# A change to a kernel

A Trainium2 kernel in raw Bass. Each change is traced through the code before it is run; then its result is given, and at the end why.

## The inputs

From the reference program:

~~~python
kernel_name = 'mk_conv_preact_d2_conv_nchw128_fa776f'
_drawn_inputs = setup_inputs
def setup_inputs(seed: int = 0):
    np.random.seed(seed)
    _w = jnp.asarray
    def _rec_inputs():
        import jax
        import jax.numpy as jnp
        _gk = jax.random.key(seed)
        x = -0.0003929 + 0.9999 * jax.random.normal(jax.random.fold_in(_gk, 1), (8, 128, 128, 128), jnp.float32)
        return x
    x = _rec_inputs()
    def _L0_conv_setup():
        import jax, jax.numpy as jnp
        import numpy as np
        HEADS = 4
        DIM_HEAD = 32
        DIM = 128
        HIDDEN = HEADS * DIM_HEAD
        key = jax.random.key(seed)
        k1, k2, k3, k4 = jax.random.split(key, 4)
        B, C, H, W = (8, DIM, 128, 128)
        x = jax.random.normal(k1, (B, C, H, W), dtype=jnp.float32)
        w_qkv = jax.random.normal(k2, (3 * HIDDEN, DIM), dtype=jnp.float32) * (1.0 / np.sqrt(DIM))
        w_out = jax.random.normal(k3, (DIM, HIDDEN), dtype=jnp.float32) * (1.0 / np.sqrt(HIDDEN))
        b_out = jax.random.normal(k4, (DIM,), dtype=jnp.float32) * 0.01
        return {'x': x, 'w_qkv': w_qkv, 'w_out': w_out, 'b_out': b_out}
    _L0_conv_all = _L0_conv_setup()
    _L0_conv_in = {k: v for k, v in _L0_conv_all.items() if k in ('w_qkv', 'w_out', 'b_out', )}
    del _L0_conv_all
    def _L1_conv_setup():
        import jax, jax.numpy as jnp
        import numpy as np
        K = 3
        OUT = 128
        PAD = K // 2
        key = jax.random.key(seed)
        k1, k2 = jax.random.split(key)
        x = jax.random.normal(k1, (32, 128, 56, 56), dtype=jnp.float32)
        weight = jax.random.normal(k2, (K * K * OUT, 128), dtype=jnp.float32) * 0.05
        return {'x': x, 'weight': weight}
    _L1_conv_all = _L1_conv_setup()
    _L1_conv_in = {k: v for k, v in _L1_conv_all.items() if k in ('weight', )}
    del _L1_conv_all
    return {
        "x": x,
        "L0_conv_w_qkv": _L0_conv_in["w_qkv"],
        "L0_conv_w_out": _L0_conv_in["w_out"],
        "L0_conv_b_out": _L0_conv_in["b_out"],
        "L1_conv_weight": _L1_conv_in["weight"],
    }
def setup_inputs(seed=0):
    import zlib
    import numpy as np
    out = dict(_drawn_inputs(seed))
    spreads = {}
    factors = {'L0_conv_b_out': 6.295}
    for name, (base, spread) in spreads.items():
        noise = np.random.default_rng([zlib.crc32(name.encode()), seed]).standard_normal(out[name].shape)
        drawn = base * np.exp(spread * noise) if base else spread * noise
        out[name] = jnp.asarray(drawn.astype(out[name].dtype))
    for name, factor in factors.items():
        out[name] = (out[name] * factor).astype(out[name].dtype)
    return out
~~~

## The kernel

This version passes the check below. Parts that the changes do not touch are left out, as marked.

~~~python
from contextlib import ExitStack
import numpy as np
import concourse.bass as bass
import concourse.mybir as mybir
IMAGES, CH, HEIGHT, WIDTH = 8, 128, 128, 128
PIXELS = HEIGHT * WIDTH
# ... lines 7 to 12 stand in the diff
TILES = PIXELS // CHUNK
SUB = CHUNK // 128
LOADS = 8
# ... lines 16 to 28 stand in the diff
        return [("stats", j) for j in range(6 * tile, 6 * tile + 6)]
    if macro == 1:
        return [[("stats", j) for j in range(24, 32)] + [("gather",)],
                [("mean",), ("variance",), ("rest",)],
# ... lines 33 to 39 stand in the diff
                [("project", j) for j in range(21, 27)],
# ... lines 41 to 47 stand in the diff
    with ctx:
        def sb(name, shape, dt=f32):
            return ctx.enter_context(nc.sbuf_tensor(name, shape, dt))
        def ps(name, shape):
            return ctx.enter_context(nc.psum_tensor(name, shape, f32))
        def sem(name):
# ... lines 54 to 66 stand in the diff
        e_chunk = sb("e_chunk", [CH, 2, CHUNK])
        et = sb("et", [128, 2, SUB, CH])
# ... lines 69 to 72 left out
        wk_raw = sb("wk_raw", [CH, CH])
        wv_sb = sb("wv_sb", [CH, CH])
# ... lines 75 to 80 stand in the diff
        wk_hi = sb("wk_hi", [CH, CH], f32r)
        wk_lo = sb("wk_lo", [CH, CH], f32r)
        chain_sb = sb("chain_sb", [CH, CH])
        a_full = sb("a_full", [CH, CH])
        a_hi = sb("a_hi", [CH, CH], f32r)
# ... lines 86 to 92 stand in the diff
        rstd = sb("rstd", [CH, 2])
        minus_half = sb("minus_half", [CH, 1])
        b_sb = sb("b_sb", [CH, 1])
        x1_bias = sb("x1_bias", [CH, 1])
        out_bias = sb("out_bias", [CH, 1])
        denom_inv = sb("denom_inv", [CH, 1])
        conv_ps = ps("conv_ps", [CH, 2, CHUNK])
# ... lines 100 to 104 left out
        mean_ps, var_ps, mat_ps = small_ps[:, 0:1], small_ps[:, 4:5], small_ps[:, 128:128 + CH]
        weights_loaded = sem("weights_loaded")
        constants_set = sem("constants_set")
        x_loaded = [sem(f"x_loaded{g}") for g in range(LOADS)]
        stage_free = [sem(f"stage_free{s}") for s in range(2)]
        moments_ready = sem("moments_ready")
        mean_done = sem("mean_done")
        shift_ready = sem("shift_ready")
# ... lines 113 to 115 left out
        rstd_ready = sem("rstd_ready")
# ... lines 117 to 133 left out
        a_ready = sem("a_ready")
        proj_hi_ready = sem("proj_hi_ready")
# ... lines 136 to 157 stand in the diff
            def step(q, conv, attend):
                def macro(i):
                    macro_step(i, q, conv, attend)
                if attend:
# ... lines 162 to 182 left out
                return [("attend", j, 2 * tile), ("attend", j + 1, 2 * tile + 1)]
# ... lines 184 to 188 left out
        def _(sp):
            def load(q, g):
                sp.dma_start(x_img[:, g * PER_LOAD * CHUNK:(g + 1) * PER_LOAD * CHUNK],
                             x[q, :, g * PER_LOAD * CHUNK:(g + 1) * PER_LOAD * CHUNK]).then_inc(x_loaded[g], 16)
            def reload(q, g):
# ... lines 194 to 201 stand in the diff
                    store(p, 2 * v + 1, 1)
            for g in range(LOADS):
# ... lines 204 to 206 left out
            def late(p, reloading):
# ... lines 208 to 217 left out
            for p in (IMAGES - 2, IMAGES - 1):
                early_stores(p, 12)
                late(p, False)
            for s in range(2):
                sp.wait_ge(stage_free[s], 16 * (IMAGES * STORES // 2 + 1))
        @block.tensor
        def _(pe):
            def three(ps_out, w_hi, w_lo, m_hi, m_lo, start, stop):
# ... lines 226 to 258 stand in the diff
                      True, True).then_inc(key_done, 1)
            def turn_x(q, j, slot):
                pe.wait_ge(xc_ready, TILES * q + j + 1)
                if not (isinstance(j, int) and j == 0):
                    pe.wait_ge(xt_ready, TILES * q + j)
                for s in range(SUB):
                    last = pe.transpose(xt_ps[:, s * 128:(s + 1) * 128], xc[:, slot, s * 128:(s + 1) * 128], ident[:, :])
                last.then_inc(xt_done, 1)
            def turn_e(q, j, slot):
# ... lines 268 to 270 left out
                for s in range(SUB):
                    last = pe.transpose(et_ps[:, s * 128:(s + 1) * 128], e_chunk[:, slot, s * 128:(s + 1) * 128], ident[:, :])
                last.then_inc(et_done, 1)
            def gram_product(q, j, slot):
# ... lines 275 to 277 left out
                for s in range(SUB):
                    last = pe.matmul(gram_ps[:, 0:GRAM], et[:, slot, s, :], xt[:, slot, s, :],
                                     start=(s == 0), stop=(s == SUB - 1))
                last.then_inc(gram_done, 1)
            def chain(q, n):
                pe.wait_ge(chain_in, CHAIN * q + n + 1)
                if n == 0:
                    last = pe.transpose(mat_ps, gram[:, ONES:ONES + CH], ident[:, :])
                elif n == 1:
                    last = pe.matmul(mat_ps, wv_sb[:, :], chain_sb[:, :], start=True, stop=True)
                elif n == 2:
                    last = pe.matmul(mat_ps, chain_sb[:, :], wo_sb[:, :], start=True, stop=True)
                else:
                    last = pe.matmul(mat_ps, wq_sb[:, :], chain_sb[:, :], start=True, stop=True)
                last.then_inc(chain_out, 1)
# ... lines 293 to 300 left out
            def macro_step(i, q, conv, attend):
                for tile in range(4):
                    work = [w for w in work_of(i, tile, attend) if w[0] not in ("stats", "gather")]
                    norm = 0 if isinstance(i, int) and i < MACROS - 1 else 1
                    parts = max(1, len(work))
                    for part in range(parts):
                        w = work[part] if work else ("rest",)
                        if w[0] == "attend":
                            j, slot = w[1], w[2] % 2
# ... lines 310 to 319 left out
                        elif w == ("first", 0):
# ... lines 321 to 323 left out
                        elif w == ("first", 1):
                            key(q, 1, 1)
# ... lines 326 to 332 stand in the diff
                            pe.wait_ge(moments_ready, 2 * q + norm + 1)
                            pe.matmul(mean_ps, gmat[:, :], moments[:, norm, 0:1], start=True, stop=True).then_inc(mean_done, 1)
# ... lines 335 to 347 stand in the diff
            def exp_chunk(q, j, k):
                act.wait_ge(max_ready, TILES * q + j + 1)
                act.activation(e_chunk[:, k % 2, :], proj_ps[:, k % 2, :], ACT.Exp, bias=neg_max[:, k % 4:k % 4 + 1],
                               scale=-1.0).then_inc(exp_ready, 1)
                act.activation(alpha[:, k % 4:k % 4 + 1], neg_max[:, (k - 1) % 4:(k - 1) % 4 + 1], ACT.Exp,
                               bias=neg_max[:, k % 4:k % 4 + 1], scale=-1.0).then_inc(alpha_ready, 1)
            def key_hi(q, j, slot):
# ... lines 355 to 357 left out
                act.activation(xs_hi[:, slot, :], xc[:, slot, :], ACT.Identity).then_inc(key_hi_ready, 1)
            def take_xt(q, j, slot):
                act.wait_ge(xt_done, TILES * q + j + 1)
                act.activation(xt[:, slot, :, ONES:GRAM], blocks(xt_ps[:, :]), ACT.Identity).then_inc(xt_ready, 1)
            def proj_hi(q, j):
# ... lines 363 to 365 left out
                    act.wait_ge(key_done, TILES * q + TILES - 1 + j)
                act.activation(xs_hi[:, j % 2, :], x_chunk(j), ACT.Identity, bias=shift[:, 0:1]).then_inc(proj_hi_ready, 1)
# ... lines 368 to 416 stand in the diff
                                take_xt(q, j + 1, (k + 1) % 2)
# ... lines 418 to 421 left out
                        elif w[0] == "scale":
# ... lines 423 to 430 left out
                        elif w == ("chain", 0):
                            proj_hi(q, 0)
                            proj_hi(q, 1)
                        elif w[0] == "project":
                            take_x1(q, conv, w[1])
                            if more(w[1], 2):
# ... lines 437 to 461 stand in the diff
            steps = [0]
            def settle(q, instruction):
                steps[0] += 1
                instruction.then_inc(dve_settled, 1)
                dve.wait_ge(dve_settled, DVE_STEPS * q + steps[0])
            def group_norm(q, norm, stage):
                n = 2 * q + norm + 1
                if stage == "gather":
                    if norm == 0:
# ... lines 471 to 473 left out
                    dve.bn_aggr(moments[:, norm, :], stats[:, :]).then_inc(moments_ready, 1)
# ... lines 475 to 481 stand in the diff
                                             op0=ALU.mult, op1=ALU.add).then_inc(var_in_ready, 1)
                else:
                    dve.wait_ge(var_done, n)
                    dve.tensor_scalar(var_eps[:, norm:norm + 1], var_ps, EPS, None, ALU.add).then_inc(var_eps_ready, 1)
            def centre(q, j, slot):
                if not (isinstance(j, int) and j < 2):
                    dve.wait_ge(xt_done, TILES * q + j - 1)
                dve.tensor_scalar(xc[:, slot, :], x_chunk(j), shift[:, 0:1], None, ALU.add).then_inc(xc_ready, 1)
            def running_max(q, j, k):
# ... lines 491 to 493 left out
                dve.tensor_scalar(e_chunk[:, k % 2, :], proj_ps[:, k % 2, :], 1.0, neg_max[:, (k - 1) % 4:(k - 1) % 4 + 1],
                                  ALU.mult, ALU.min, accum_out=neg_max[:, k % 4:k % 4 + 1]).then_inc(max_ready, 1)
            def key_lo(q, j, slot):
                dve.wait_ge(key_hi_ready, TILES * q + j + 1)
                dve.tensor_tensor(xs_lo[:, slot, :], xc[:, slot, :], xs_hi[:, slot, :].bitcast(f32),
                                  ALU.subtract).then_inc(key_lo_ready, 1)
            def take_et(q, j, slot):
                dve.wait_ge(et_done, TILES * q + j + 1)
                dve.tensor_copy(et[:, slot, :, :], blocks(et_ps[:, :])).then_inc(et_ready, 1)
            def add_gram(q, j, k):
# ... lines 504 to 506 left out
                dve.scalar_tensor_tensor(out=gram[:, :], in0=gram[:, :], scalar=alpha[:, k % 4:k % 4 + 1],
                                         in1=gram_ps[:, 0:GRAM], op0=ALU.mult, op1=ALU.add).then_inc(gram_added, 1)
            def proj_lo(q, j):
                dve.wait_ge(proj_hi_ready, TILES * q + j + 1)
# ... lines 511 to 528 stand in the diff
                dve.wait_ge(rstd_ready, 2 * q + 1)
                settle(q, dve.tensor_scalar(wk_tmp[:, :], wk_raw[:, :], rstd[:, 0:1], -1.0, ALU.mult, ALU.mult))
                settle(q, dve.tensor_copy(wk_hi[:, :], wk_tmp[:, :]))
                dve.tensor_tensor(wk_lo[:, :], wk_tmp[:, :], wk_hi[:, :].bitcast(f32), ALU.subtract).then_inc(wk_ready, 1)
                key_lo(q, 0, 0)
                key_lo(q, 1, 1)
            def chain(q, n):
                if n == 0:
                    dve.wait_ge(gram_added, (TILES + 1) * (q + 1))
# ... lines 538 to 553 stand in the diff
                                                       in1=ident[:, :], op0=ALU.mult, op1=ALU.add))
# ... lines 555 to 576 stand in the diff
                                dve.wait_ge(x_loaded[j // PER_LOAD], 16 * (q + 1))
                            ins = dve.bn_stats(stats[:, 6 * j:6 * j + 6], x_chunk(j))
                            if j == TILES - 1:
                                settle(q, ins)
                        elif w[0] in ("gather", "mean", "variance"):
# ... lines 582 to 593 left out
                        elif w[0] == "attend":
# ... lines 595 to 601 left out
                            if more(j, 1):
# ... lines 603 to 608 stand in the diff
                            if more(j, 2):
                                proj_lo(q, j + 2)
                            dve.wait_ge(x1_ready, TILES * q + j + 1)
                            ins = dve.bn_stats(stats[:, 6 * j:6 * j + 6], x1_chunk(j))
                            if j == TILES - 1:
# ... lines 614 to 648 stand in the diff
            def rstd_of(q, norm):
# ... lines 650 to 665 stand in the diff
    x = np.asarray(x)
# ... lines 667 to 672 stand in the diff
        "w_value": np.ascontiguousarray(w_qkv[2 * CH:3 * CH].T),
# ... lines 674 to 685 stand in the diff
    result = run_bass_kernel_spmd(nc, [{f"in_{n}": arrays[n] for n in _ORDER}], core_ids=[0])
    return result.results[0]["out"].reshape(x.shape)
~~~

## The check

Each version is built for the chip and then run in the instruction-level simulator with its race detector on. The run must end, and the outputs must be finite and agree with the reference within bounds. A version can fail by a data race, a semaphore race, a deadlock, NaN or inf, wrong values, a read of memory that it has not written, or a refusal by the build. The simulator fills memory that was never written with NaN and refuses most reads of bytes that still belong to an earlier tile. The race detector takes semaphore waits and drains, with what follows from them, as order. Queue order serves between TensorE's matmuls and transposes, except in the row-tile case below; on another engine it does not order a compute instruction's write after an earlier compute instruction's read, whatever the distance. It also counts as data races, when nothing orders them, two engines on one PSUM bank and 32-partition quadrant, reads included; two matmuls from different row tiles of one tiling mode into one bank and quadrant; and two Pool instructions in which different Q7 cores both read or both write the same 16 partitions, the cores being counted from each operand's start partition. A wait on an engine's compute instruction covers its earlier compute instructions. Most reads of SBUF or PSUM bytes last written under another tensor's name are refused, padding included.

## Change 1, to the kernel above

~~~diff
--- before.py
+++ after.py
@@ -7,6 +7,7 @@
 GROUPS = 32
 HEADS = 4
 TAPS = 9
+KSIZE = 3
 EPS = 1e-5
 CHUNK = 512
 ROWS = CHUNK // WIDTH
@@ -16,13 +17,18 @@
 PER_LOAD = TILES // LOADS
 STORES = TILES // 2
 MACROS = TILES // 4
-RING = 4 * ROWS + 2
+CT = 2 * CHUNK
+CTILES = PIXELS // CT
+PAIRS = CT // (2 * WIDTH)
+UNITS = 4
+M1, M2, M0, M3 = range(UNITS)
 PADDED = WIDTH + 2
+COLUMNS = (0, 2, 1)
 ONES = 1
 GRAM = ONES + CH
 HUGE = 3.0e38
-CENTRE = TAPS // 2
-W_PIECES = [[3], [0, 1, 2], [5, 6, 7, 8], [CENTRE]]
+W_PIECES = [(M1, 0, 1), (M1, 1, 2), (M1, 2, 3), (M2, 0, 2), (M2, 2, 3), (M0, 0, 3), (M3, 0, 3)]
+OUT_BIAS_AT = 2
 CHAIN = 4
 def attention_work(macro, tile):
     if macro == 0:
@@ -33,7 +39,7 @@
                 [("scale",)],
                 [("first", 0), ("first", 1), ("first", 2)]][tile]
     if macro == 6:
-        return [("chain", n) for n in range(CHAIN)] + [("rest",)] if tile == 0 else \
+        return [("rest",)] + [("chain", n) for n in range(CHAIN)] + [("rest",)] if tile == 0 else \
                [("project", j) for j in range(5 * tile - 5, 5 * tile)]
     if macro == 7:
         return [[("project", j) for j in range(15, 21)],
@@ -41,7 +47,7 @@
                 [("project", j) for j in range(27, 32)],
                 [("mean",), ("variance",), ("rest",)]][tile]
 ATTEND = range(2, 6)
-def build(nc, x, w_key, w_value, w_query, w_out, b_out, w_conv, identity, group_mean, head_mask, out):
+def build(nc, x, w_key, w_value, w_query, w_out, b_out, w_top, w_middle, w_bottom, identity, group_mean, head_mask, out):
     f32, f32r = mybir.dt.float32, mybir.dt.float32r
     ALU, ACT = mybir.AluOpType, mybir.ActivationFunctionType
     ctx = ExitStack()
@@ -54,13 +60,16 @@
             return ctx.enter_context(nc.semaphore(name))
         x_img = sb("x_img", [CH, PIXELS])
         x1_img = sb("x1_img", [CH, PIXELS])
-        ring_hi = sb("ring_hi", [CH, RING, PADDED], f32r)
-        ring_lo = sb("ring_lo", [CH, RING, PADDED], f32r)
-        wc_raw = sb("wc_raw", [CH, TAPS * CH])
-        wc_mid = sb("wc_mid", [CH, CH])
-        wc_hi = sb("wc_hi", [CH, TAPS * CH], f32r)
-        wc_lo = sb("wc_lo", [CH, TAPS * CH], f32r)
-        out_stage = sb("out_stage", [CH, 2, 2 * CHUNK])
+        t_rows = sb("t_rows", [CH, UNITS, PAIRS, WIDTH])
+        win_hi = sb("win_hi", [CH, UNITS, PAIRS, PADDED], f32r)
+        win_lo = sb("win_lo", [CH, UNITS, PAIRS, PADDED], f32r)
+        wc_raw = sb("wc_raw", [CH, UNITS, KSIZE * CH])
+        wc_g1 = sb("wc_g1", [CH, KSIZE * CH])
+        wc_mid = sb("wc_mid", [CH, 2, CH])
+        wc_hi = sb("wc_hi", [CH, UNITS, KSIZE * CH], f32r)
+        wc_lo = sb("wc_lo", [CH, UNITS, KSIZE * CH], f32r)
+        m1_sb = sb("m1_sb", [CH, CHUNK])
+        out_stage = sb("out_stage", [CH, 2, CT])
         xc = sb("xc", [CH, 2, CHUNK])
         xs_hi = sb("xs_hi", [CH, 2, CHUNK], f32r)
         xs_lo = sb("xs_lo", [CH, 2, CHUNK], f32r)
@@ -75,6 +84,7 @@
         wq_sb = sb("wq_sb", [CH, CH])
         wo_sb = sb("wo_sb", [CH, CH])
         ident = sb("ident", [CH, CH])
+        half_ident = sb("half_ident", [CH, CH])
         gmat = sb("gmat", [CH, CH])
         mask = sb("mask", [CH, CH])
         wk_tmp = sb("wk_tmp", [CH, CH])
@@ -86,7 +96,9 @@
         a_lo = sb("a_lo", [CH, CH], f32r)
         stats = sb("stats", [CH, TILES * 6])
         moments = sb("moments", [CH, 2, 2])
-        shift = sb("shift", [CH, 2])
+        shift = sb("shift", [CH, 1])
+        x1_shift2 = sb("x1_shift2", [CH, 1])
+        x1_mean = sb("x1_mean", [CH, 1])
         dev = sb("dev", [CH, 2])
         var_in = sb("var_in", [CH, 2])
         var_eps = sb("var_eps", [CH, 2])
@@ -136,22 +148,43 @@
         proj_lo_ready = sem("proj_lo_ready")
         proj_done = sem("proj_done")
         x1_ready = sem("x1_ready")
-        ring_hi_ready = sem("ring_hi_ready")
-        ring_lo_ready = sem("ring_lo_ready")
+        rows_made = sem("rows_made")
+        win_hi_ready = sem("win_hi_ready")
+        win_lo_ready = sem("win_lo_ready")
         wc_mid_ready = sem("wc_mid_ready")
         wc_hi_ready = sem("wc_hi_ready")
         wc_lo_ready = sem("wc_lo_ready")
-        conv_done = sem("conv_done")
-        conv_taken = sem("conv_taken")
+        unit_done = sem("unit_done")
+        m1_taken = sem("m1_taken")
+        m2_taken = sem("m2_taken")
+        y_made = sem("y_made")
         out_bias_ready = sem("out_bias_ready")
+        weights_combined = sem("weights_combined")
         dve_settled = sem("dve_settled")
-        DVE_STEPS = 10
+        DVE_STEPS = 9
         def x_chunk(j):
             return x_img[:, bass.ds(j * CHUNK, CHUNK)]
         def x1_chunk(j):
             return x1_img[:, bass.ds(j * CHUNK, CHUNK)]
         def rows(ap):
             return ap.rearrange("c (r w) -> c r w", w=WIDTH)
+        def row_pairs(start, pairs=PAIRS):
+            return x1_img[:, bass.ds(start, 2 * pairs * WIDTH)].rearrange("c (p two w) -> c two p w", two=2, w=WIDTH)
+        def stage_rows(slot, which):
+            return out_stage[:, slot, :].rearrange("c (p two w) -> c two p w", two=2, w=WIDTH)[:, which]
+        def next_units(i, tile, last_round):
+            t = 2 * i + tile // 2
+            if tile % 2 == 0:
+                return [(t, M0), (t, M3)]
+            if last_round and tile == 3:
+                return []
+            return [(t + 1, M1), (t + 1, M2)]
+        def places(work):
+            if not work or work[0][0] == "stats":
+                return (0, 0), 0
+            return {2: ((0, 0), 1), 3: ((0, 0), 2), 5: ((1, 2), 3), 6: ((1, 2), 3)}.get(len(work), ((0, 0), 0))
+        def known(t, value):
+            return isinstance(t, int) and t == value
         def blocks(ap):
             return ap.rearrange("n (s c) -> n s c", c=CH)
         def image_steps(engine, macro_step, transition):
@@ -194,8 +227,8 @@
                 sp.wait_ge(proj_lo_ready, TILES * (q - 1) + PER_LOAD * (g + 1))
                 load(q, g)
             def store(p, u, slot):
-                sp.wait_ge(conv_taken, TILES * p + 2 * u + 2)
-                sp.dma_start(out[p, :, bass.ds(u * 2 * CHUNK, 2 * CHUNK)], out_stage[:, slot, :]).then_inc(stage_free[slot], 16)
+                sp.wait_ge(y_made, 2 * CTILES * p + 2 * u + 2)
+                sp.dma_start(out[p, :, bass.ds(u * CT, CT)], out_stage[:, slot, :]).then_inc(stage_free[slot], 16)
             def early_stores(p, count):
                 with sp.Fori(0, count // 2) as v:
                     store(p, 2 * v, 0)
@@ -226,33 +259,32 @@
                 pe.matmul(ps_out, w_hi, m_hi, start=start, stop=False)
                 pe.matmul(ps_out, w_hi, m_lo, start=False, stop=False)
                 return pe.matmul(ps_out, w_lo, m_hi, start=False, stop=stop)
-            def conv_taps(p, i, tile, part, parts):
-                taps = [tap for piece in W_PIECES for tap in piece]
-                t = 4 * i + tile
-                first_tile = isinstance(i, int) and t == 0
-                last_tile = isinstance(i, int) and t == TILES - 1
-                if part == 0:
-                    pe.wait_ge(ring_lo_ready, TILES * p + t + (1 if last_tile else 2))
-                    if not isinstance(i, int) or t > 1:
-                        pe.wait_ge(conv_taken, TILES * p + t - 1)
-                    elif t == 1:
-                        pe.wait_ge(out_bias_ready, p + 1)
-                lo, hi = TAPS * part // parts, TAPS * (part + 1) // parts
-                for n in range(lo, hi):
-                    tap = taps[n]
-                    dy, dx = tap // 3, tap % 3
-                    if first_tile:
-                        for k, piece in enumerate(W_PIECES):
-                            if piece[0] == tap:
-                                pe.wait_ge(wc_lo_ready, len(W_PIECES) * p + k + 1)
-                    w = slice(tap * CH, (tap + 1) * CH)
-                    r0 = 1 if first_tile and dy == 0 else 0
-                    r1 = ROWS - 1 if last_tile and dy == 2 else ROWS
-                    window = (slice(None), slice(ROWS * tile + dy + r0, ROWS * tile + dy + r1), slice(dx, dx + WIDTH))
-                    last = three(rows(conv_ps[:, tile % 2, :])[:, r0:r1, :], wc_hi[:, w], wc_lo[:, w],
-                                 ring_hi[window], ring_lo[window], n == 0, n == TAPS - 1)
-                if part == parts - 1:
-                    last.then_inc(conv_done, 1)
+            def conv_part(p, i, tile, part, parts):
+                t = 2 * i + tile // 2
+                first = M1 if tile % 2 == 0 else M0
+                entries = [(unit, c) for unit in (first, first + 1) for c in range(KSIZE)]
+                for unit, c in entries[len(entries) * part // parts:len(entries) * (part + 1) // parts]:
+                    if c == 0:
+                        pe.wait_ge(win_lo_ready, UNITS * (CTILES * p + t) + unit + 1)
+                        if unit == M0:
+                            pe.wait_ge(m1_taken, CTILES * p + t + 1)
+                        elif unit == M3:
+                            pe.wait_ge(m2_taken, CTILES * p + t + 1)
+                        elif not known(t, 0):
+                            pe.wait_ge(y_made, 2 * (CTILES * p + t - 1) + unit - M1 + 1)
+                        elif unit == M2:
+                            pe.wait_ge(out_bias_ready, p + 1)
+                    if known(t, 0):
+                        for n, (piece_unit, c0, _) in enumerate(W_PIECES):
+                            if (piece_unit, c0) == (unit, c):
+                                pe.wait_ge(wc_lo_ready, len(W_PIECES) * p + n + 1)
+                    w = slice(c * CH, (c + 1) * CH)
+                    dx = COLUMNS[c]
+                    last = three(rows(conv_ps[:, unit % 2, :]), wc_hi[:, unit, w], wc_lo[:, unit, w],
+                                 win_hi[:, unit, :, dx:dx + WIDTH], win_lo[:, unit, :, dx:dx + WIDTH],
+                                 c == 0, c == KSIZE - 1)
+                    if c == KSIZE - 1:
+                        last.then_inc(unit_done, 1)
             def key(q, j, slot):
                 pe.wait_ge(key_lo_ready, TILES * q + j + 1)
                 three(proj_ps[:, slot, :], wk_hi[:, :], wk_lo[:, :], xs_hi[:, slot, :], xs_lo[:, slot, :],
@@ -326,7 +358,7 @@
                         elif w == ("first", 2):
                             turn_e(q, 0, 0)
                         if conv:
-                            conv_taps(q - 1, i, tile, part, parts)
+                            conv_part(q - 1, i, tile, part, parts)
                         if w[0] == "attend":
                             gram_product(q, w[1], w[2] % 2)
                         elif w[0] == "mean":
@@ -335,13 +367,14 @@
                         elif w[0] == "variance":
                             pe.wait_ge(var_in_ready, 2 * q + norm + 1)
                             pe.matmul(var_ps, gmat[:, :], var_in[:, norm:norm + 1], start=True, stop=True).then_inc(var_done, 1)
-            pe.wait_ge(weights_loaded, 16 * 9)
+            pe.wait_ge(weights_loaded, 16 * 11)
             pe.wait_ge(constants_set, 4)
             image_steps(pe, macro_step, lambda q, conv, attend: None)
         @block.scalar
         def _(act):
             for dst, src in ((ident, identity), (gmat, group_mean), (mask, head_mask), (wk_raw, w_key), (wv_sb, w_value),
-                             (wq_sb, w_query), (wo_sb, w_out), (b_sb, b_out), (wc_raw, w_conv)):
+                             (wq_sb, w_query), (wo_sb, w_out), (b_sb, b_out), (wc_raw[:, M0, :], w_top), (wc_g1, w_middle),
+                             (wc_raw[:, M3, :], w_bottom)):
                 act.dma_start(dst[:, :], src).then_inc(weights_loaded, 16)
             for slot in range(2):
                 act.sem_inc(stage_free[slot], 16)
@@ -368,49 +401,32 @@
             def take_x1(q, conv, j):
                 act.wait_ge(proj_done, TILES * q + j + 1)
                 if conv:
-                    act.wait_ge(ring_lo_ready, TILES * (q - 1) + j + 1)
+                    act.wait_ge(rows_made, UNITS * (CTILES * (q - 1) + min((j + 1) // 2, CTILES - 1) + 1))
                 act.activation(x1_chunk(j), proj_ps[:, j % 2, :], ACT.Identity, bias=x1_bias[:, 0:1]).then_inc(x1_ready, 1)
-            def split_rows(p, t, tile, top, bottom, ring_fresh=False):
-                if not ring_fresh and (not isinstance(t, int) or t != 2):
-                    act.wait_ge(conv_done, TILES * p + t - 2)
-                src = rows(x1_chunk(t))
-                r0 = 1 + ROWS * tile
-                if top:
-                    act.activation(ring_hi[:, 0, 1:1 + WIDTH], src[:, ROWS - 1, :], ACT.Identity, bias=shift[:, 1:2])
-                if bottom:
-                    act.activation(ring_hi[:, RING - 1, 1:1 + WIDTH], src[:, 0, :], ACT.Identity, bias=shift[:, 1:2])
-                act.activation(ring_hi[:, r0:r0 + ROWS, 1:1 + WIDTH], src, ACT.Identity,
-                               bias=shift[:, 1:2]).then_inc(ring_hi_ready, 1)
-            def take_conv(p, i, tile):
-                t = 4 * i + tile
-                slot = (tile // 2) % 2
-                act.wait_ge(conv_done, TILES * p + t + 1)
-                if tile % 2 == 0:
-                    act.wait_ge(stage_free[slot], 16 * (MACROS * p + i + 1))
-                act.activation(out_stage[:, slot, (tile % 2) * CHUNK:(tile % 2 + 1) * CHUNK], conv_ps[:, tile % 2, :],
-                               ACT.Identity, bias=out_bias[:, 0:1]).then_inc(conv_taken, 1)
+            def window_hi(p, t, unit, fresh=False):
+                u = UNITS * (CTILES * p + t) + unit
+                act.wait_ge(rows_made, u + 1)
+                if not fresh:
+                    act.wait_ge(unit_done, u - UNITS + 1)
+                act.activation(win_hi[:, unit, :, 1:1 + WIDTH], t_rows[:, unit, :, :], ACT.Identity,
+                               bias=x1_shift2[:, 0:1] if unit == M1 else 0.0).then_inc(win_hi_ready, 1)
+            def take_m1(p, t):
+                act.wait_ge(unit_done, UNITS * (CTILES * p + t) + M1 + 1)
+                if not known(t, 0):
+                    act.wait_ge(m2_taken, CTILES * p + t)
+                act.activation(m1_sb[:, :], conv_ps[:, M1 % 2, :], ACT.Identity).then_inc(m1_taken, 1)
             def macro_step(i, q, conv, attend):
                 last_round = isinstance(i, int) and i == MACROS - 1
-                def finish_tile(tile):
-                    if tile > 0:
-                        take_conv(q - 1, i, tile - 1)
-                    elif not isinstance(i, int) or i > 0:
-                        take_conv(q - 1, i - 1, 3)
-                def split_ahead(tile):
-                    if not (last_round and tile >= 2):
-                        ahead = (tile + 2) % 4
-                        split_rows(q - 1, 4 * i + tile + 2, ahead, ahead == 3 and not last_round, ahead == 0)
                 for tile in range(4):
                     work = work_of(i, tile, attend)
-                    late = 1 if work and work[0][0] == "project" else 0
-                    if conv and not late:
-                        finish_tile(tile)
-                        split_ahead(tile)
-                    for n, w in enumerate(work):
-                        if conv and late and n == 1:
-                            finish_tile(tile)
-                        if conv and late and n == 2:
-                            split_ahead(tile)
+                    windows_at, middle_at = places(work)
+                    prepared = next_units(i, tile, last_round) if conv else []
+                    for n, w in enumerate(work or [("rest",)]):
+                        for (t, unit), at in zip(prepared, windows_at):
+                            if n == at:
+                                window_hi(q - 1, t, unit, fresh=known(t, 0))
+                        if conv and n == middle_at and tile % 2 == 0:
+                            take_m1(q - 1, 2 * i + tile // 2)
                         if w[0] == "attend":
                             j, k = w[1], w[2]
                             if more(j, 1):
@@ -437,25 +453,21 @@
                                 proj_hi(q, w[1] + 2)
             def transition(q, conv, attend):
                 if attend:
-                    act.wait_ge(shift_ready, 2 * q + 2)
-                    split_rows(q, 0, 0, False, False, ring_fresh=not conv)
-                    split_rows(q, 1, 1, False, False, ring_fresh=not conv)
+                    window_hi(q, 0, M1, fresh=not conv)
+                    window_hi(q, 0, M2, fresh=not conv)
                     act.wait_ge(rstd_ready, 2 * q + 2)
-                    if conv:
-                        act.wait_ge(conv_done, TILES * q)
-                    for k, piece in enumerate(W_PIECES):
-                        w = slice(piece[0] * CH, (piece[-1] + 1) * CH)
-                        if piece == [CENTRE]:
+                    for n, (unit, c0, c1) in enumerate(W_PIECES):
+                        w = slice(c0 * CH, c1 * CH)
+                        if conv:
+                            act.wait_ge(unit_done, UNITS * (CTILES * q - 1) + unit + 1)
+                        if unit in (M1, M2) and c0 == KSIZE - 1:
                             act.wait_ge(wc_mid_ready, q + 1)
-                            act.activation(wc_hi[:, w], wc_mid[:, :], ACT.Identity).then_inc(wc_hi_ready, 1)
+                            act.activation(wc_hi[:, unit, w], wc_mid[:, unit, :], ACT.Identity).then_inc(wc_hi_ready, 1)
                         else:
-                            act.activation(wc_hi[:, w], wc_raw[:, w], ACT.Identity, scale=rstd[:, 1:2]).then_inc(wc_hi_ready, 1)
-                if conv:
-                    take_conv(q - 1, MACROS - 1, 3)
-                if attend:
-                    act.wait_ge(out_bias_ready, q + 1)
+                            act.activation(wc_hi[:, unit, w], wc_raw[:, unit, w], ACT.Identity,
+                                           scale=rstd[:, 1:2]).then_inc(wc_hi_ready, 1)
             act.wait_ge(constants_set, 4)
-            act.wait_ge(weights_loaded, 16 * 9)
+            act.wait_ge(weights_loaded, 16 * 11)
             image_steps(act, macro_step, transition)
         @block.vector
         def _(dve):
@@ -475,7 +487,11 @@
                 elif stage == "mean":
                     dve.wait_ge(mean_done, n)
                     dve.wait_ge(moments_ready, n)
-                    dve.tensor_scalar(shift[:, norm:norm + 1], mean_ps, -1.0, None, ALU.mult).then_inc(shift_ready, 1)
+                    if norm == 0:
+                        dve.tensor_scalar(shift[:, :], mean_ps, -1.0, None, ALU.mult).then_inc(shift_ready, 1)
+                    else:
+                        dve.tensor_scalar(x1_shift2[:, :], mean_ps, -2.0, None, ALU.mult)
+                        dve.tensor_copy(x1_mean[:, :], mean_ps).then_inc(shift_ready, 1)
                     settle(q, dve.tensor_tensor(dev[:, norm:norm + 1], moments[:, norm, 0:1], mean_ps, ALU.subtract))
                     dve.scalar_tensor_tensor(out=var_in[:, norm:norm + 1], in0=dev[:, norm:norm + 1],
                                              scalar=dev[:, norm:norm + 1], in1=moments[:, norm, 1:2],
@@ -511,18 +527,43 @@
                 dve.scalar_tensor_tensor(out=xs_lo[:, j % 2, :], in0=x_chunk(j), scalar=shift[:, 0:1],
                                          in1=xs_hi[:, j % 2, :].bitcast(f32), op0=ALU.add,
                                          op1=ALU.subtract).then_inc(proj_lo_ready, 1)
-            def split_rows(p, t, tile, top, bottom):
-                dve.wait_ge(ring_hi_ready, TILES * p + t + 1)
-                src = rows(x1_chunk(t))
-                r0 = 1 + ROWS * tile
-                for slot, row in ((0, ROWS - 1),) * top + ((RING - 1, 0),) * bottom:
-                    dve.scalar_tensor_tensor(out=ring_lo[:, slot, 1:1 + WIDTH], in0=src[:, row, :], scalar=shift[:, 1:2],
-                                             in1=ring_hi[:, slot, 1:1 + WIDTH].bitcast(f32), op0=ALU.add, op1=ALU.subtract)
-                dve.scalar_tensor_tensor(out=ring_lo[:, r0:r0 + ROWS, 1:1 + WIDTH], in0=src, scalar=shift[:, 1:2],
-                                         in1=ring_hi[:, r0:r0 + ROWS, 1:1 + WIDTH].bitcast(f32), op0=ALU.add,
-                                         op1=ALU.subtract).then_inc(ring_lo_ready, 1)
+            def window_lo(p, t, unit):
+                dve.wait_ge(win_hi_ready, UNITS * (CTILES * p + t) + unit + 1)
+                hi = win_hi[:, unit, :, 1:1 + WIDTH].bitcast(f32)
+                lo = win_lo[:, unit, :, 1:1 + WIDTH]
+                if unit == M1:
+                    dve.scalar_tensor_tensor(out=lo, in0=t_rows[:, unit, :, :], scalar=x1_shift2[:, 0:1], in1=hi,
+                                             op0=ALU.add, op1=ALU.subtract).then_inc(win_lo_ready, 1)
+                else:
+                    dve.tensor_tensor(lo, t_rows[:, unit, :, :], hi, ALU.subtract).then_inc(win_lo_ready, 1)
+            def take_m2(p, t, slot, i):
+                dve.wait_ge(unit_done, UNITS * (CTILES * p + t) + M2 + 1)
+                dve.wait_ge(m1_taken, CTILES * p + t + 1)
+                dve.wait_ge(stage_free[slot], 16 * (MACROS * p + i + 1))
+                dve.tensor_tensor(stage_rows(slot, 0), rows(m1_sb[:, :]), rows(conv_ps[:, M2 % 2, :]), ALU.add)
+                dve.tensor_tensor(stage_rows(slot, 1), rows(m1_sb[:, :]), rows(conv_ps[:, M2 % 2, :]),
+                                  ALU.subtract).then_inc(m2_taken, 1)
+            def finish_rows(p, t, slot, which):
+                unit = M3 if which else M0
+                dve.wait_ge(unit_done, UNITS * (CTILES * p + t) + unit + 1)
+                dve.wait_ge(m2_taken, CTILES * p + t + 1)
+                dve.scalar_tensor_tensor(out=stage_rows(slot, which), in0=rows(conv_ps[:, unit % 2, :]),
+                                         scalar=out_bias[:, 0:1], in1=stage_rows(slot, which), op0=ALU.add,
+                                         op1=ALU.add).then_inc(y_made, 1)
+            def prepare_weights():
+                dve.wait_ge(weights_loaded, 16 * 11)
+                ends = wc_raw[:, M1, :]
+                dve.tensor_tensor(ends, wc_raw[:, M0, :], wc_raw[:, M3, :], ALU.add).then_inc(weights_combined, 1)
+                dve.wait_ge(weights_combined, 1)
+                dve.tensor_tensor(wc_raw[:, M2, :], ends, wc_g1[:, :], ALU.subtract).then_inc(weights_combined, 1)
+                dve.tensor_tensor(ends, ends, wc_g1[:, :], ALU.add).then_inc(weights_combined, 1)
+                dve.wait_ge(weights_combined, 3)
+                dve.tensor_scalar(wc_raw[:, M1:M2 + 1, :], wc_raw[:, M1:M2 + 1, :], 0.5, None,
+                                  ALU.mult).then_inc(weights_combined, 1)
+                dve.tensor_scalar(half_ident[:, :], ident[:, :], 0.5, None, ALU.mult).then_inc(weights_combined, 1)
+                dve.wait_ge(weights_combined, 5)
             def start_attention(q):
-                dve.wait_ge(weights_loaded, 16 * 9)
+                dve.wait_ge(weights_loaded, 16 * 11)
                 centre(q, 0, 0)
                 centre(q, 1, 1)
                 dve.tensor_tensor(x1_bias[:, :], b_sb[:, :], shift[:, 0:1], ALU.subtract)
@@ -538,16 +579,16 @@
                     settle(q, dve.reciprocal(denom_inv[:, :], gram[:, 0:1]))
                     dve.tensor_scalar(gram[:, ONES:ONES + CH], gram[:, ONES:ONES + CH], denom_inv[:, 0:1], None,
                                       ALU.mult).then_inc(chain_in, 1)
-                    proj_lo(q, 0)
-                    proj_lo(q, 1)
                     dve.wait_ge(chain_out, CHAIN * q + 1)
                     dve.tensor_scalar(chain_sb[:, :], mat_ps, rstd[:, 0:1], None, ALU.mult).then_inc(chain_in, 1)
                 elif n == 1:
                     dve.wait_ge(chain_out, CHAIN * q + 2)
                     dve.tensor_tensor(chain_sb[:, :], mat_ps, mask[:, :], ALU.mult).then_inc(chain_in, 1)
+                    proj_lo(q, 0)
                 elif n == 2:
                     dve.wait_ge(chain_out, CHAIN * q + 3)
                     dve.tensor_copy(chain_sb[:, :], mat_ps).then_inc(chain_in, 1)
+                    proj_lo(q, 1)
                 else:
                     dve.wait_ge(chain_out, CHAIN * q + 4)
                     settle(q, dve.scalar_tensor_tensor(out=a_full[:, :], in0=mat_ps, scalar=rstd[:, 0:1],
@@ -555,22 +596,26 @@
                     settle(q, dve.tensor_copy(a_hi[:, :], a_full[:, :]))
                     dve.tensor_tensor(a_lo[:, :], a_full[:, :], a_hi[:, :].bitcast(f32), ALU.subtract).then_inc(a_ready, 1)
             def macro_step(i, q, conv, attend):
-                if isinstance(i, int) and i == 0:
+                if known(i, 0):
                     steps[0] = 0
-                norm = 1 if isinstance(i, int) and i == MACROS - 1 else 0
-                last_round = isinstance(i, int) and i == MACROS - 1
-                def split_ahead(tile):
-                    if not (last_round and tile >= 2):
-                        ahead = (tile + 2) % 4
-                        split_rows(q - 1, 4 * i + tile + 2, ahead, ahead == 3 and not last_round, ahead == 0)
+                last_round = known(i, MACROS - 1)
+                norm = 1 if last_round else 0
                 for tile in range(4):
                     work = work_of(i, tile, attend)
-                    late = 1 if work and work[0][0] == "project" else 0
-                    if conv and not late:
-                        split_ahead(tile)
-                    for n, w in enumerate(work):
-                        if conv and late and n == 2:
-                            split_ahead(tile)
+                    windows_at, middle_at = places(work)
+                    prepared = next_units(i, tile, last_round) if conv else []
+                    t, slot = 2 * i + tile // 2, tile // 2
+                    for n, w in enumerate(work or [("rest",)]):
+                        if conv and n == windows_at[0]:
+                            if tile % 2 == 1:
+                                take_m2(q - 1, t, slot, i)
+                            elif not known(t, 0):
+                                finish_rows(q - 1, t - 1, 1 - slot, 1)
+                        for (ahead, unit), at in zip(prepared, windows_at):
+                            if n == at:
+                                window_lo(q - 1, ahead, unit)
+                        if conv and n == middle_at and tile % 2 == 1:
+                            finish_rows(q - 1, t, slot, 0)
                         if w[0] == "stats":
                             j = w[1]
                             if j % PER_LOAD == 0:
@@ -603,6 +648,8 @@
                                 take_et(q, j + 1, (k + 1) % 2)
                             add_gram(q, j, k)
                         elif w[0] == "chain":
+                            if w[1] == 0 and not conv:
+                                prepare_weights()
                             chain(q, w[1])
                         elif w[0] == "project":
                             j = w[1]
@@ -614,35 +661,42 @@
                                 settle(q, ins)
                                 group_norm(q, 1, "gather")
             def transition(q, conv, attend):
-                if not attend:
-                    return
-                split_rows(q, 0, 0, False, False)
-                split_rows(q, 1, 1, False, False)
-                dve.wait_ge(rstd_ready, 2 * q + 2)
-                settle(q, dve.scalar_tensor_tensor(out=wc_mid[:, :], in0=wc_raw[:, CENTRE * CH:(CENTRE + 1) * CH],
-                                                   scalar=rstd[:, 1:2], in1=ident[:, :], op0=ALU.mult, op1=ALU.add))
-                dve.sem_inc(wc_mid_ready, 1)
-                for k, piece in enumerate(W_PIECES):
-                    w = slice(piece[0] * CH, (piece[-1] + 1) * CH)
-                    dve.wait_ge(wc_hi_ready, len(W_PIECES) * q + k + 1)
-                    if piece == [CENTRE]:
-                        dve.tensor_tensor(wc_lo[:, w], wc_mid[:, :], wc_hi[:, w].bitcast(f32),
-                                          ALU.subtract).then_inc(wc_lo_ready, 1)
-                    else:
-                        dve.scalar_tensor_tensor(out=wc_lo[:, w], in0=wc_raw[:, w], scalar=rstd[:, 1:2],
-                                                 in1=wc_hi[:, w].bitcast(f32), op0=ALU.mult,
-                                                 op1=ALU.subtract).then_inc(wc_lo_ready, 1)
-                if conv:
-                    dve.wait_ge(conv_taken, TILES * q)
-                dve.tensor_scalar(out_bias[:, :], shift[:, 1:2], -1.0, None, ALU.mult).then_inc(out_bias_ready, 1)
-                assert steps[0] == DVE_STEPS, steps[0]
+                if attend:
+                    window_lo(q, 0, M1)
+                    window_lo(q, 0, M2)
+                    dve.wait_ge(rstd_ready, 2 * q + 2)
+                    centre_column = slice((KSIZE - 1) * CH, KSIZE * CH)
+                    dve.scalar_tensor_tensor(out=wc_mid[:, M1, :], in0=wc_raw[:, M1, centre_column],
+                                             scalar=rstd[:, 1:2], in1=half_ident[:, :], op0=ALU.mult, op1=ALU.add)
+                    dve.scalar_tensor_tensor(out=wc_mid[:, M2, :], in0=wc_raw[:, M2, centre_column],
+                                             scalar=rstd[:, 1:2], in1=half_ident[:, :], op0=ALU.mult,
+                                             op1=ALU.subtract).then_inc(wc_mid_ready, 1)
+                    for n, (unit, c0, c1) in enumerate(W_PIECES):
+                        w = slice(c0 * CH, c1 * CH)
+                        dve.wait_ge(wc_hi_ready, len(W_PIECES) * q + n + 1)
+                        if unit in (M1, M2) and c0 == KSIZE - 1:
+                            dve.wait_ge(wc_mid_ready, q + 1)
+                            dve.tensor_tensor(wc_lo[:, unit, w], wc_mid[:, unit, :], wc_hi[:, unit, w].bitcast(f32),
+                                              ALU.subtract).then_inc(wc_lo_ready, 1)
+                        else:
+                            dve.scalar_tensor_tensor(out=wc_lo[:, unit, w], in0=wc_raw[:, unit, w], scalar=rstd[:, 1:2],
+                                                     in1=wc_hi[:, unit, w].bitcast(f32), op0=ALU.mult,
+                                                     op1=ALU.subtract).then_inc(wc_lo_ready, 1)
+                        if n == OUT_BIAS_AT:
+                            if conv:
+                                finish_rows(q - 1, CTILES - 1, 1, 1)
+                                dve.wait_ge(y_made, 2 * CTILES * q)
+                            dve.tensor_copy(out_bias[:, :], x1_mean[:, :]).then_inc(out_bias_ready, 1)
+                    assert steps[0] == DVE_STEPS, steps[0]
+                elif conv:
+                    finish_rows(q - 1, CTILES - 1, 1, 1)
             dve.wait_ge(constants_set, 4)
             dve.memset(gram[:, :], 0.0).then_inc(gram_added, 1)
             image_steps(dve, macro_step, transition)
         @block.gpsimd
         def _(pool):
-            pool.memset(ring_hi[:, :, :].bitcast(f32), 0.0).then_inc(constants_set, 1)
-            pool.memset(ring_lo[:, :, :].bitcast(f32), 0.0).then_inc(constants_set, 1)
+            pool.memset(win_hi[:, :, :, :].bitcast(f32), 0.0).then_inc(constants_set, 1)
+            pool.memset(win_lo[:, :, :, :].bitcast(f32), 0.0).then_inc(constants_set, 1)
             pool.memset(xt[:, :, :, 0:ONES], 1.0).then_inc(constants_set, 1)
             pool.memset(minus_half[:, :], -0.5).then_inc(constants_set, 1)
             pool.wait_ge(constants_set, 4)
@@ -650,16 +704,46 @@
                 pool.wait_ge(var_eps_ready, 2 * q + norm + 1)
                 pool.tensor_tensor(rstd[:, norm:norm + 1], var_eps[:, norm:norm + 1], minus_half[:, :],
                                    ALU.pow).then_inc(rstd_ready, 1)
+            def make_rows(p, t, unit, fresh=False):
+                if not fresh and unit in (M1, M0):
+                    pool.wait_ge(win_lo_ready, UNITS * (CTILES * p + t - 1) + unit + 2)
+                dst = t_rows[:, unit, :, :]
+                here = row_pairs(t * CT)
+                if unit == M1:
+                    pool.tensor_tensor(dst, here[:, 0], here[:, 1], ALU.add).then_inc(rows_made, 1)
+                elif unit == M2:
+                    pool.tensor_tensor(dst, here[:, 1], here[:, 0], ALU.subtract).then_inc(rows_made, 1)
+                elif unit == M0 and known(t, 0):
+                    pool.tensor_scalar(dst[:, 0, :], here[:, 1, 0], -1.0, x1_mean[:, 0:1], ALU.mult, ALU.add)
+                    pool.tensor_tensor(dst[:, 1:, :], row_pairs(WIDTH, PAIRS - 1)[:, 0], here[:, 1, 1:],
+                                       ALU.subtract).then_inc(rows_made, 1)
+                elif unit == M0:
+                    pool.tensor_tensor(dst, row_pairs(t * CT - WIDTH)[:, 0], here[:, 1], ALU.subtract).then_inc(rows_made, 1)
+                elif known(t, CTILES - 1):
+                    pool.tensor_scalar(dst[:, PAIRS - 1, :], here[:, 0, PAIRS - 1], -1.0, x1_mean[:, 0:1], ALU.mult, ALU.add)
+                    pool.tensor_tensor(dst[:, 0:PAIRS - 1, :], here[:, 0, 1:], here[:, 0, 0:PAIRS - 1],
+                                       ALU.subtract).then_inc(rows_made, 1)
+                else:
+                    pool.tensor_tensor(dst, row_pairs(t * CT + 2 * WIDTH)[:, 0], here[:, 0],
+                                       ALU.subtract).then_inc(rows_made, 1)
             def macro_step(i, q, conv, attend):
                 for tile in range(4):
+                    if conv:
+                        for t, unit in next_units(i, tile, known(i, MACROS - 1)):
+                            make_rows(q - 1, t, unit, fresh=known(t, 0))
                     for w in work_of(i, tile, attend):
                         if w[0] == "variance" and i < MACROS - 1:
                             rstd_of(q, 0)
             def transition(q, conv, attend):
                 if attend:
+                    pool.wait_ge(shift_ready, 2 * q + 2)
+                    if conv:
+                        pool.wait_ge(win_lo_ready, UNITS * CTILES * q)
+                    make_rows(q, 0, M1, fresh=True)
+                    make_rows(q, 0, M2, fresh=True)
                     rstd_of(q, 1)
             image_steps(pool, macro_step, transition)
-_ORDER = ["x", "w_key", "w_value", "w_query", "w_out", "b_out", "w_conv", "identity", "group_mean", "head_mask"]
+_ORDER = ["x", "w_key", "w_value", "w_query", "w_out", "b_out", "w_top", "w_middle", "w_bottom", "identity", "group_mean", "head_mask"]
 def kernel(x, L0_conv_w_qkv, L0_conv_w_out, L0_conv_b_out, L1_conv_weight):
     import concourse.bacc as bacc
     from concourse.bass_utils import run_bass_kernel_spmd
@@ -667,6 +751,8 @@
     w_qkv = np.asarray(L0_conv_w_qkv)
     per_group = CH // GROUPS
     channel = np.arange(CH)
+    w_rows = np.asarray(L1_conv_weight).reshape(KSIZE, KSIZE, CH, CH)[:, list(COLUMNS)].transpose(0, 3, 1, 2)
+    w_rows = np.ascontiguousarray(w_rows).reshape(KSIZE, CH, KSIZE * CH)
     arrays = {
         "x": x.reshape(IMAGES, CH, PIXELS),
         "w_key": np.ascontiguousarray(w_qkv[CH:2 * CH].T),
@@ -674,12 +760,12 @@
         "w_query": np.ascontiguousarray(w_qkv[0:CH]),
         "w_out": np.ascontiguousarray(np.asarray(L0_conv_w_out).T),
         "b_out": np.asarray(L0_conv_b_out).reshape(CH, 1),
-        "w_conv": np.ascontiguousarray(np.asarray(L1_conv_weight).reshape(TAPS, CH, CH).transpose(2, 0, 1)).reshape(CH, TAPS * CH),
+        "w_top": w_rows[0], "w_middle": w_rows[1], "w_bottom": w_rows[2],
         "identity": np.eye(CH, dtype=np.float32),
         "group_mean": ((channel[:, None] // per_group == channel[None, :] // per_group) / per_group).astype(np.float32),
         "head_mask": (channel[:, None] // (CH // HEADS) == channel[None, :] // (CH // HEADS)).astype(np.float32),
     }
-    nc = bacc.Bacc("TRN2", target_bir_lowering=False, num_devices=1)
+    nc = bacc.Bacc("TRN2", target_bir_lowering=False, num_devices=1, dynamic_dma_scratch_size=2048)
     args = [nc.dram_tensor(f"in_{n}", arrays[n].shape, mybir.dt.float32, kind="ExternalInput").ap() for n in _ORDER]
     args.append(nc.dram_tensor("out", (IMAGES, CH, PIXELS), mybir.dt.float32, kind="ExternalOutput").ap())
     build(nc, *args)
~~~

### Trace

1. The hunks, in order.
 - Constants: `CT` = 1024, `CTILES` = 16, `PAIRS` = 4. Units are M1=0, M2=1, M0=2, M3=3; `COLUMNS`, seven `W_PIECES` and an extra ("rest",) in macro 6 are added.
 - Buffers: the rings become `t_rows`, `win_hi`, `win_lo`. `wc_*` get a unit axis. `wc_g1`, `m1_sb`, `half_ident`, `x1_shift2`, `x1_mean` are new.
 - Semaphores: `rows_made`, `win_*_ready`, `unit_done`, `m1_taken`, `m2_taken`, `y_made`, `weights_combined`; `DVE_STEPS` goes from 10 to 9.
 - SP: stores wait on `y_made`.
 - PE: `conv_part` writes `conv_ps` banks `unit % 2`; 11 weight loads are awaited.
 - ACT: `window_hi`, `take_m1`, weight pieces.
 - DVE: `window_lo`, `take_m2`, `finish_rows`, `prepare_weights`, moved `proj_lo`, `transition`.
 - Pool: `make_rows` and new memsets.
 - Host: three weight arrays and a DMA scratch of 2048.

2. Is the algebra right? For a pair with rows d1, d2, previous d0 and next d3, M1 = (d1+d2)(g0+g1+g2)/2 and M2 = (d2-d1)(g0-g1+g2)/2. M0 = (d0-d2)g0 and M3 = (d3-d1)g2. M1+M2+M0 gives d0g0+d1g1+d2g2, and M1-M2+M3 gives d1g0+d2g1+d3g2. `take_m2` and `finish_rows` add exactly these. The mean cancels in the differences; M1 gets `mean_ps, -2.0`. At t=0 the missing row becomes x1·(-1)+mean, and likewise at t=15. The residual enters g1: plus half in M1, minus half in M2, as `half_ident` with `add` and `subtract` does. Column index 2 is dx=1, the centre. The values agree.

3. Row indices: `row_pairs(WIDTH, PAIRS - 1)[:, 0]` gives rows 1, 3, 5, the d0 rows for pairs 1 to 3. For t=8, `t*CT - WIDTH` begins at row 63, giving 63, 65, 67, 69. At t=14, `t*CT + 2*WIDTH` begins at row 114 and covers eight rows, up to 121. No range leaves the image.

4. Can ACT overwrite x1 while Pool still needs it? `take_x1` waits `rows_made` for min((j+1)//2, 15)+1 tiles. For j=4 that is 12, meaning tiles 0 to 2. Chunk 4 is read by tile 2 and by M3 of tile 1, both covered. For j=5 it is 16, which includes M0 of tile 3, the reader of the last row of chunk 5. For j=31 it is 64. Pool makes M0 and M3 of tile 15 at macro 7 tile 2, before j=29 needs them, so neither overwrite nor stall follows.

5. PSUM: bank 0 holds M1, then M0; bank 1 holds M2, then M3. PE waits `m1_taken` before M0 and `m2_taken` before M3. For M1 of t=5, p=0 it waits `y_made` ≥ 2·4+1 = 9, which is M0 of t=4 finished; M2 waits for 10. ACT reads bank 0 after `unit_done`, and DVE reads bank 1 in `take_m2`. Banks are handed over in turn.

6. Staging: `take_m2` waits `stage_free` and `m1_taken`; its second instruction raises `m2_taken`, and a wait on that covers the first. `finish_rows` waits it before its in-place add. `m1_sb` is rewritten only after `m2_taken` for t-1. Slot stores wait `y_made` 2u+2. These hold together.

7. Does the order of parts deadlock? In macro 6 tile 0 there are six parts; PE runs M1 c0, c1, c2 in parts 0 to 2. `take_m1` is at n=3 on ACT. DVE does `finish_rows` for the previous M3 at n=1, before chain 0, and PE needs it only at M2 in part 3. With five parts, M0 ends in part 2 and `finish_rows` is at n=3. `proj_lo` moves later, and its `proj_hi` comes at ACT's chain 0, so no cycle appears.

8. Window reuse: `make_rows` for M0 of t waits `win_lo_ready` 4(t-1)+4; DVE's `window_lo` itself waited `win_hi_ready`, so ACT's read is covered as well. ACT's `unit_done` wait covers PE's reads of `win_hi`, and DVE follows it through `win_hi_ready`. The edge columns come from the Pool memsets, before PE passes `constants_set` 4.

9. Space, with the buffers seen: images 131072, `t_rows` 8192, windows 16640, `wc_raw/hi/lo` 18432, `wc_g1` 1536, `wc_mid` 1024, `m1_sb` 2048, `out_stage` 8192, `xc/xs` 12288, `e_chunk` and `et` 8192, and about fifteen 512-byte matrices, 7680. That is 215296, plus `xt`, `gram`, `stats` and columns, roughly 6000. The Trainium skill's SBUF page gives 224 KiB = 229376 active bytes; less 2048 of scratch, 227328. Some declarations are left out, so the total is not exact, but it seems to fit.

10. `prepare_weights`, run once at ("chain", 0) of the first image. `ends` is `wc_raw[:, M1, :]`.
 - Instruction A writes `ends` and increments to 1; `dve.wait_ge(weights_combined, 1)` follows.
 - Instruction B, `dve.tensor_tensor(wc_raw[:, M2, :], ends, wc_g1[:, :], ALU.subtract)`, reads `ends` and increments to 2.
 - Instruction C, `dve.tensor_tensor(ends, ends, wc_g1[:, :], ALU.add)`, writes `ends` and increments to 3.
 - Then comes `dve.wait_ge(weights_combined, 3)`.

 What orders C's write after B's read? The wait for 1 precedes B, and the wait for 3 follows C. Nothing waits for 2, and there is no drain. Both are Vector instructions, and the check says that queue order off TensorE does not order a write after an earlier read. B and C touch the same 1536 bytes in all 128 partitions. This pair is unordered on every schedule.

11. Other neighbours on DVE. `x1_shift2` is read in `window_lo` after `win_hi_ready`, which follows `rows_made` and `shift_ready`. `out_bias` is rewritten after `dve.wait_ge(y_made, 2 * CTILES * q)`, and its first reader waits on a unit that PE starts only after `out_bias_ready`. `wc_mid` is read after its own semaphore. The scaling by 0.5 comes after the wait for 3 and the pieces after the wait for 5. Removing the settled `wc_mid` accounts for `DVE_STEPS` 9. Each DVE instruction has at most one PSUM tensor input.

12. Weighing: arithmetic, banks, staging and slots are consistent. The remaining fault is the write of `ends` by C right after B's read, on an engine whose queue order does not count for that. It would be met in image 0, before any convolution uses the weights, and does not depend on timing. The forecast is a data race report on `wc_raw`.

Verdict before the run: it fails with a data race (chance of passing: 7 in 100).

### Result

The version passed the check.

## Why change 1 passed

A near version failed with a data race:

~~~text
RaceCondition: Single-core race (core 0)
WRITE(out_bias) without proper synchronization with prior op READ(out_bias) which is DVE instruction #713, but this WRITE is only synchronized with DVE instructions through #709.
[cut]
~~~

From that version to this one:

~~~diff
--- before.py
+++ after.py
@@ -686,4 +686,5 @@
                             if conv:
                                 finish_rows(q - 1, CTILES - 1, 1, 1)
+                                dve.wait_ge(y_made, 2 * CTILES * q)
                             dve.tensor_copy(out_bias[:, :], x1_mean[:, :]).then_inc(out_bias_ready, 1)
                     assert steps[0] == DVE_STEPS, steps[0]
~~~

The place most easily broken is the rewrite of `out_bias` between images. In `transition`, `finish_rows(q - 1, CTILES - 1, 1, 1)` reads it through `scalar=out_bias[:, 0:1]`, and `dve.tensor_copy(out_bias[:, :], x1_mean[:, :])` then overwrites it on the same engine.

The check states that off TensorE queue order does not order a write after an earlier read. `dve.wait_ge(y_made, 2 * CTILES * q)` supplies the order. With p = q - 1, the image's 32 `finish_rows` calls bring `y_made` to 32q, and the last is this very call, so the wait passes only once that read has completed.

The near version lacks only that line. Its message names `out_bias`, with the read at #713 and the write synchronized through #709; the pair is likely this last `finish_rows` and the copy.

The pair in `prepare_weights` that the trace blamed was not reported. `dve.tensor_tensor(ends, ends, wc_g1[:, :], ALU.add)` reads `ends` as well as writing it. That its own read replaces the earlier one in the detector's record is likely; no run isolates it (not run). For silicon, the Trainium skill's VectorE page says that a next op that is not held starts before the pipe has emptied, and these operands all start in one quadrant, so by its model nothing holds the second op; the page does not settle whether the earlier read is over, and the pass itself proves nothing there.

On a chip. No chip run of this version is shown, and a pass in the simulator leaves that open.

The trace in hindsight. What step 12 drew from step 10 went wrong. Step 10 called the read in `dve.tensor_tensor(wc_raw[:, M2, :], ends, wc_g1[:, :], ALU.subtract)` and the write in `dve.tensor_tensor(ends, ends, wc_g1[:, :], ALU.add)` unordered on every schedule, and step 12 turned that into the forecast of a report, with 7 in 100 left for a pass.

It is true that no wait for 2 stands between them. What was assumed is that the detector treats an in-place operation like a plain overwrite. The printed line shows `ends` as input and output; that was a reason to leave more than 7 in 100 for a pass, though the stated rule alone does not promise the exemption.

Step 11 did quote `dve.wait_ge(y_made, 2 * CTILES * q)`, the line that decides, but did not count that the preceding `finish_rows` makes the increment to 32q. The space sum of step 9, 215296, recounts correctly, as do the `rows_made` counts of step 4.

To carry over. When a vector instruction rewrites a per-partition scalar that a preceding vector instruction read, look for a wait or an explicit drain that covers that read, such as a wait whose count only that reader's own increment, or a later vector instruction's, completes. Treat an in-place update after a read of the same bytes as a separate, less certain case.
